# A change to a kernel

A Trainium2 kernel in Tile for eight cores. Each change is traced through the code before it is run; then its result is given, and at the end why.

## The inputs

From the reference program:

~~~python
kernel_name = 'mk_conv_seq_d4_conv_nchw256_d85dd5'
~~~

The reference program's inputs, by name, type and shape, before any split over the cores:

~~~text
x: bfloat16 [1, 256, 64, 64]
L0_conv_Wf: bfloat16 [256, 256]
L0_conv_Wg: bfloat16 [256, 256]
L0_conv_Wh: bfloat16 [256, 256]
L0_conv_Wv: bfloat16 [256, 256]
L0_conv_Wm: bfloat16 [256, 256]
L1_conv_wq: bfloat16 [32, 256]
L1_conv_bq: bfloat16 [32]
L1_conv_wk: bfloat16 [32, 256]
L1_conv_bk: bfloat16 [32]
L1_conv_wv: bfloat16 [256, 256]
L1_conv_bv: bfloat16 [256]
L1_conv_gamma: bfloat16 [1]
L2_conv_Wq: bfloat16 [256, 256]
L2_conv_bq: bfloat16 [256]
L2_conv_Wk: bfloat16 [256, 256]
L2_conv_bk: bfloat16 [256]
L2_conv_Wv: bfloat16 [256, 256]
L2_conv_bv: bfloat16 [256]
L2_conv_Wo: bfloat16 [256, 256]
L2_conv_bo: bfloat16 [256]
L3_conv_g_w: bfloat16 [128, 256]
L3_conv_g_b: bfloat16 [128]
L3_conv_theta_w: bfloat16 [128, 256]
L3_conv_theta_b: bfloat16 [128]
L3_conv_phi_w: bfloat16 [128, 256]
L3_conv_phi_b: bfloat16 [128]
L3_conv_W_w: bfloat16 [256, 128]
L3_conv_W_b: bfloat16 [256]
~~~

## The kernel

This version passes the check below.

~~~python
import concourse.bass as bass
from concourse import mybir
from concourse.kernels.custom_comms.mesh import tile_mesh_allgather_device, tile_mesh_alltoall_device
from concourse.masks import make_identity
AF = mybir.ActivationFunctionType
ALU = mybir.AluOpType
BF = mybir.dt.bfloat16
F32 = mybir.dt.float32
RG = [list(range(8))]
BANK = 2048
KEYS = [0, 1, 2, 3]
SHIFT = -24.0
def input_shard_spec():
    return {}
class Acc:
    def __init__(self, total, make):
        self.tile = None
        self.total = total
        self.done = 0
        self.make = make
        self.group = None
def when_done(accs, fn):
    g = [len(accs), fn]
    for a in accs:
        a.group = g
def mix(a, b):
    t = [((i + 0.5) / len(a), 0, x) for i, x in enumerate(a)] + [((i + 0.5) / len(b), 1, x) for i, x in enumerate(b)]
    return [x for _, _, x in sorted(t, key=lambda y: y[:2])]
class Kern:
    def __init__(self, tc, ins, outs):
        self.tc, self.nc, self.ins, self.out = tc, tc.nc, ins, outs[0]
        self.queue = []
        self.pending = []
        self.par = 0
        self.posts = []
        self.fill = []
        self.sbanks = ((0, 3), (3, 3))
        self.n = 0
        self.kv = {}
        self.ready = set()
        self.count = 0
        self.sent = {}
        self.lag = 6
        self.misc = 7
    def name(self, s):
        self.n += 1
        return f"{s}{self.n}"
    def ps(self, bank, shape, dt=F32, nm="m"):
        return self.psum.tile(shape, dt, name=self.name(nm), offset=bank * BANK)
    def sb(self, shape, dt, nm):
        return self.const.tile(shape, dt, name=nm)
    def tmp(self, shape, dt, tag, bufs=2):
        return self.work.tile(shape, dt, name=self.name(tag), tag=tag, bufs=bufs)
    def unit(self, banks):
        nc = self.nc
        S = self.ps(self.sbanks[self.par][0], [128, len(banks) * 512], nm="S")
        self.par ^= 1
        runs = []
        for b, bank in enumerate(banks):
            i = 0
            while i < len(bank):
                j = i + 1
                while j < len(bank) and bank[j]["id"] == bank[i]["id"] and bank[j]["qc"] == bank[j - 1]["qc"] + 128:
                    j += 1
                runs.append((i, b, (j - i) * 128, bank[i]))
                i = j
        for i, b, n, pc in sorted(runs, key=lambda r: (r[0], r[1])):
            o = b * 512 + i * 128
            nc.tensor.matmul(S[:, o : o + n], pc["k"], pc["q"](pc["qc"], n), start=True, stop=True)
        used = sum(len(b) for b in banks) * 128
        P = self.tmp([128, 1536], BF, "P", 7)
        nc.scalar.activation(P[:, :used], S[:, :used], AF.Exp, bias=SHIFT)
        self.pending.append([
            (P[:, b * 512 + i * 128 : b * 512 + i * 128 + 128], pc["pv"]) for b, bank in enumerate(banks) for i, pc in enumerate(bank)
        ])
        self.tick()
        for _ in range(2):
            if len(self.pending) > self.lag:
                self.pv()
        if not self.tick() and self.fill:
            self.fill.pop(0)()
    def spin(self, n, bank=None):
        t = self.ps(self.sbanks[self.par][0] if bank is None else bank, [128, 512])
        for i in range(n):
            self.nc.tensor.matmul(t[:], self.warm[:, 0:128], self.warm[:], start=True, stop=True)
    def tick(self):
        if not self.posts:
            return False
        self.posts[0][0] -= 1
        if self.posts[0][0] <= 0:
            self.posts.pop(0)[1]()
        return True
    def pv(self):
        for lhsT, (acc, (lo, hi), rhs) in self.pending.pop(0):
            if acc.tile is None:
                acc.tile = acc.make()
            acc.done += 1
            self.nc.tensor.matmul(acc.tile[:, lo:hi], lhsT, rhs, start=acc.done == 1, stop=acc.done == acc.total)
            if acc.done == acc.total and acc.group:
                acc.group[0] -= 1
                if acc.group[0] == 0:
                    acc.group[1]()
    def emit(self):
        q = self.queue
        while q and callable(q[0]):
            q.pop(0)()
        n = 0
        while n < min(self.sbanks[self.par][1], len(q)) and not callable(q[n]):
            n += 1
        u = [q.pop(0) for _ in range(n)]
        for bank in u:
            for pc in bank:
                for key in pc.get("need", ()):
                    while key not in self.ready:
                        self.step()
        if u:
            fresh = [self.count - self.sent[k] for bank in u for pc in bank for k in pc.get("need", ()) if k in self.sent]
            if fresh and min(fresh) < 2:
                self.spin(3 * (2 - min(fresh)))
            self.count += 1
            self.unit(u)
    def step(self):
        if self.posts:
            self.spin(2)
            self.posts.pop(0)[1]()
        else:
            self.pv()
    def run_queue(self):
        while self.queue:
            self.emit()
        while self.pending:
            self.pv()
        while self.posts:
            self.posts.pop(0)[1]()
    def evac_T(self, srcs, dst, bank, rows=128, eng=None):
        nc = self.nc
        pt = self.ps(bank, [128, len(srcs), rows], BF, "pt")
        for i, s in enumerate(srcs):
            nc.tensor.transpose(pt[:, i, :], s, self.ident[:rows, :rows])
        if eng is nc.scalar:
            nc.scalar.copy(dst, pt[:])
        else:
            nc.vector.tensor_copy(dst, pt[:])
    def load_w(self, key, nm, eng=None):
        o, c = self.ins[key].shape
        P = min(o, 128)
        t = self.sb([P, max(1, o // 128), c], BF, nm + "_n")
        (eng or self.nc.sync).dma_start(t[:], self.ins[key][:, :].rearrange("(k p) c -> p k c", p=P))
        return t
    def wT(self, nat, nm, bank, eng=None):
        P, ko, c = nat.shape
        t = self.sb([128, c // 128, ko * P], BF, nm + "T")
        srcs = [nat[:, k, kc * 128 : (kc + 1) * 128] for kc in range(c // 128) for k in range(ko)]
        self.evac_T(srcs, t[:].rearrange("p a (k o) -> p (a k) o", k=ko), bank, P, eng)
        return t
    def col(self, key, nm, rep=1):
        nc = self.nc
        n = self.ins[key].shape[0]
        p = min(n, 128)
        raw = self.sb([p * rep, max(1, n // 128)], BF, nm + "_r")
        for r in range(rep):
            nc.sync.dma_start(raw[r * p : (r + 1) * p, :], self.ins[key][:].rearrange("(k p) -> p k", p=p))
        def f32():
            f = self.sb([p * rep, max(1, n // 128)], F32, nm)
            nc.vector.tensor_copy(f[:], raw[:])
            return f
        return raw, f32
    def run(self):
        tc = self.tc
        with tc.sbuf_pool(name="const", bufs=1) as self.const, tc.sbuf_pool(name="work", bufs=2) as self.work, tc.psum_pool(
            name="ps", bufs=1
        ) as self.psum:
            with tc.manual_schedule(engines={mybir.EngineType.PE, mybir.EngineType.Activation, mybir.EngineType.DVE}):
                self.body()
    def body(self):
        nc, ins = self.nc, self.ins
        sb = self.sb
        Wf = self.load_w("L0_conv_Wf", "Wf", nc.scalar)
        Wg = self.load_w("L0_conv_Wg", "Wg", nc.scalar)
        pid = nc.sync.partition_id()
        xf = ins["x"][0].rearrange("c h w -> c (h w)")
        xs = sb([128, 2, 16, 32], BF, "xs")
        for kc in range(2):
            v = xf[kc * 128 : (kc + 1) * 128, :].rearrange("c (nb n) -> c nb n", n=256)
            nc.sync.dma_start(xs[:, kc], v[:, :, bass.ds(pid * 32, 32)])
        Wh = self.load_w("L0_conv_Wh", "Wh")
        xo = sb([128, 2, 4, 128], BF, "xo")
        for kc in range(2):
            v = xf[kc * 128 : (kc + 1) * 128, :].rearrange("c (p m) -> c p m", p=4)
            nc.sync.dma_start(xo[:, kc], v[:, :, bass.ds(pid * 128, 128)])
        xo = xo[:].rearrange("c k p m -> c k (p m)")
        warm = self.warm = sb([128, 512], BF, "warm")
        nc.vector.memset(warm[:].bitcast(F32), 0.0)
        self.ident = sb([128, 128], BF, "ident")
        make_identity(nc, self.ident[:])
        KZ = sb([128, 16, 256], BF, "KZ")
        QT = sb([128, 4, 8, 8, 16], BF, "QT")
        kzf = KZ[:].rearrange("p a b -> p (a b)").bitcast(F32)
        qzf = QT[:].rearrange("d p r o n -> d (p r o n)").bitcast(F32)
        nc.vector.memset(kzf[:, 0:512], 0.0)
        nc.vector.memset(qzf[:, 0:512], 0.0)
        nc.vector.memset(kzf[:, 512:2048], 0.0)
        nc.gpsimd.memset(qzf[:, 512:2048], 0.0)
        self.shift = sb([128, 1], F32, "shift")
        nc.gpsimd.memset(self.shift[:], SHIFT)
        V0 = sb([128, 2, 16, 33], BF, "V0")
        nc.gpsimd.memset(V0[:, :, :, 32:33], 1.0)
        s0 = 32.0 ** -0.5
        self.spin(4, 5)
        WfT = self.wT(Wf, "Wf", 0, nc.scalar)
        WgT = self.wT(Wg, "Wg", 1)
        self.spin(5, 5)
        def qproj(p, bank=None):
            pq = self.ps(bank or self.misc, [128, 4, 64])
            for g in range(4):
                for kc in range(2):
                    nc.tensor.matmul(pq[:, g], xs[:, kc, 4 * g : 4 * g + 4, :], WfT[:, kc, p * 64 : p * 64 + 64], start=kc == 0, stop=kc == 1)
            return pq
        def qevac(p, pq, j, hf, eng):
            dst = QT[0:32, p].rearrange("d r o (g j) -> d j (r o) g", j=4)[:, j]
            src = pq[32 * j : 32 * j + 32].rearrange("d g x -> d x g")
            if hf is not None:
                dst, src = dst[:, hf * 32 : hf * 32 + 32], src[:, hf * 32 : hf * 32 + 32]
            if eng is nc.scalar:
                nc.scalar.activation(dst, src, AF.Copy, scale=s0)
            else:
                nc.vector.tensor_scalar(dst, src, s0, None, ALU.mult)
        def qfull(p):
            pq = qproj(p)
            for j in range(4):
                qevac(p, pq, j, None, nc.vector)
        def kproj(g, bank=None):
            pk = self.ps(bank or self.misc, [128, 256])
            for kc in range(2):
                nc.tensor.matmul(pk[:], xs[:, kc, 4 * g : 4 * g + 4, :], WgT[:, kc, :], start=kc == 0, stop=kc == 1)
            return pk
        def kevac(g, pk, j, eng):
            dst, src = KZ[0:32, 4 * g + j, :], pk[32 * j : 32 * j + 32, :]
            if eng is nc.scalar:
                nc.scalar.copy(dst, src)
            else:
                nc.vector.tensor_copy(dst, src)
        W = {}
        def vprep():
            W["h"] = self.wT(Wh, "Wh", 7)
        def vproj(oc, bank):
            pv = self.ps(bank, [128, 16, 32])
            for kc in range(2):
                nc.tensor.matmul(
                    pv[:].rearrange("o a b -> o (a b)"),
                    W["h"][:, kc, oc * 128 : (oc + 1) * 128],
                    xs[:, kc].rearrange("c a b -> c (a b)"),
                    start=kc == 0, stop=kc == 1,
                )
            nc.vector.tensor_copy(V0[:, oc, :, 0:32], pv[:])
        pq = qproj(0, 6)
        pk = kproj(0, 7)
        for j in range(4):
            qevac(0, pq, j, 0, nc.scalar if j < 2 else nc.vector)
        kevac(0, pk, 0, nc.scalar)
        kevac(0, pk, 1, nc.vector)
        def pre0():
            kevac(0, pk, 2, nc.vector)
            kevac(0, pk, 3, nc.vector)
            vprep()
            for j in range(4):
                qevac(0, pq, j, 1, nc.vector)
        def pre1():
            vproj(1, 6)
            self.lag = 2
        def kmore(g):
            pk = kproj(g, 7)
            for j in range(4):
                kevac(g, pk, j, nc.vector)
        stats = sb([128, 56], F32, "stats")
        wnat = {}
        for key, nm in (
            ("L0_conv_Wv", "Wv0"), ("L0_conv_Wm", "Wm0"), ("L1_conv_wq", "wq1"), ("L1_conv_wk", "wk1"), ("L1_conv_wv", "wv1"),
        ):
            wnat[nm] = self.load_w(key, nm)
        bk1 = self.col("L1_conv_bk", "bk1", 4)
        bv1 = self.col("L1_conv_bv", "bv1")
        gr = sb([128, 1], BF, "gam_r")
        nc.sync.dma_start(gr[:], ins["L1_conv_gamma"][:].unsqueeze(0).broadcast_to([128, 1]))
        for key, nm in (
            ("L2_conv_Wq", "q2"), ("L2_conv_Wk", "k2"), ("L2_conv_Wv", "v2"), ("L2_conv_Wo", "o2"),
            ("L3_conv_theta_w", "t3"), ("L3_conv_phi_w", "p3"), ("L3_conv_g_w", "g3"), ("L3_conv_W_w", "w3"),
        ):
            wnat[nm] = self.load_w(key, nm)
        def prep_out0a():
            W["v0"] = self.wT(wnat["Wv0"], "Wv0", self.misc)
        def prep_out0b():
            t = sb([128, 2, 256], BF, "WvmT")
            pw = self.ps(self.misc, [128, 2, 256])
            for hd in range(2):
                for m in range(2):
                    nc.tensor.matmul(pw[:, hd], wnat["Wm0"][:, m, hd * 128 : (hd + 1) * 128], W["v0"][:, m, :], start=m == 0, stop=m == 1)
            nc.vector.tensor_copy(t[:], pw[:])
            W["vm"] = t
        def rep4(nm, out):
            def f():
                t = self.wT(wnat[nm], nm, self.misc)
                r = sb([128, 2, 4, 32], BF, nm + "r")
                for i in range(4):
                    nc.vector.tensor_copy(r[:, :, i, :], t[:])
                W[out] = r
            return f
        cols = {k: self.col(*a) for k, a in dict(
            bq2=("L2_conv_bq", "bq2"), bv2=("L2_conv_bv", "bv2"), bo2=("L2_conv_bo", "bo2"),
            bt3=("L3_conv_theta_b", "bt3"), bg3=("L3_conv_g_b", "bg3"), bw3=("L3_conv_W_b", "bw3"),
        ).items()}
        def prep1b():
            gm = sb([128, 1], F32, "gam")
            nc.vector.tensor_copy(gm[:], gr[:])
            gbv = sb([128, 2], F32, "gbv")
            nc.vector.tensor_scalar(gbv[:], bv1[0][:], gm[:, 0:1], None, ALU.mult)
            W["gam"], W["gbv"], W["bk1"] = gm, gbv, bk1[1]()
        def prepw(nm, out=None):
            def f():
                W[out or nm] = self.wT(wnat[nm], nm, self.misc)
            return f
        def bias_through(nm, wT, b, braw, n):
            pb = self.ps(self.misc, [128, 2])
            for ch in range(2):
                for kc in range(n):
                    nc.tensor.matmul(pb[:, ch : ch + 1], wT[:, kc, ch * 128 : (ch + 1) * 128], braw[:, kc : kc + 1], start=kc == 0, stop=kc == n - 1)
            t = sb([128, 2], F32, nm)
            nc.vector.tensor_tensor(t[:], pb[:], b[:], ALU.add)
            return t
        def prep2():
            W["bq2"] = cols["bq2"][1]()
            W["bo2"] = bias_through("bo2p", W["o2"], cols["bo2"][1](), cols["bv2"][0], 2)
        def prep3():
            W["bt3"] = cols["bt3"][1]()
            W["bo3"] = bias_through("bo3p", W["w3"], cols["bw3"][1](), cols["bg3"][0], 1)
        self.fill = [
            pre0, lambda: kmore(1), lambda: vproj(0, 6), lambda: kmore(2), pre1, lambda: None, lambda: kmore(3), lambda: None,
            prep_out0a, prep_out0b, prep1b, rep4("wq1", "q1"), rep4("wk1", "k1"), prepw("wv1", "v1"), lambda: qfull(1),
            prepw("q2"), prepw("k2"), prepw("v2"), lambda: qfull(2),
            prepw("o2"), prep2, prepw("t3"), prepw("p3"), prepw("g3"), prepw("w3"), prep3, lambda: qfull(3),
        ]
        fills = {1: 15, 2: 19, 3: 27}
        nfill = len(self.fill)
        X = {i: sb([128, 2, 512], F32, f"X{i}") for i in (1, 2, 3)}
        XB = {i: sb([128, 2, 512], BF, f"XB{i}") for i in (1, 2, 3)}
        q1 = sb([128, 512], BF, "q1t")
        q2 = sb([128, 2, 512], BF, "q2t")
        q3 = sb([128, 512], BF, "q3t")
        kv = self.kv
        for layer, nk, nv in ((1, 128, 258), (2, 256, 260), (3, 128, 130)):
            for p in KEYS:
                kv[layer, p] = sb([128, 8, nk], BF, f"gk{layer}_{p}"), sb([128, 8, nv], BF, f"gv{layer}_{p}")
        def gather(layer, p, kt, vt):
            gk, gv = kv[layer, p]
            with self.tc.collective(replica_groups=RG, shared_outs=[gk[:], gv[:]], sems=2) as cc:
                for sem, g, t in zip(cc.sems, (gk, gv), (kt, vt)):
                    cc.remote_dma_broadcast_einops(g[:], t[:], remote_sem=sem, repeat="R p f -> S p R f")
                for sem, g in zip(cc.sems, (gk, gv)):
                    cc.wait_inc(sem, 16, acquire=[g[:]])
            self.ready.add((layer, p))
            self.sent[layer, p] = self.count
        def rng(blocks):
            return slice(blocks[0] * 128, blocks[-1] * 128 + 128)
        def proj1(p):
            xb, sl = XB[1], rng([p])
            kt, vt = sb([128, 128], BF, f"k1_{p}"), sb([128, 258], BF, f"v1_{p}")
            nc.gpsimd.memset(vt[:, 256:258], 1.0)
            pp = self.ps(self.misc, [128, 384])
            for kc in range(2):
                nc.tensor.matmul(pp[:, 0:128], W["q1"][:, kc].rearrange("c a b -> c (a b)"), xb[:, kc, sl], start=kc == 0, stop=kc == 1)
            for kc in range(2):
                nc.tensor.matmul(pp[:, 128:384], xb[:, kc, sl], W["v1"][:, kc, :], start=kc == 0, stop=kc == 1)
            (nc.scalar.copy if p == 3 else nc.vector.tensor_copy)(kt[:], pp[:, 0:128])
            nc.vector.tensor_copy(vt[:, 0:256], pp[:, 128:384])
            gather(1, p, kt, vt)
        def projq1(p):
            sl = rng([p])
            pp = self.ps(self.misc, [128, 128])
            for kc in range(2):
                nc.tensor.matmul(pp[:], W["k1"][:, kc].rearrange("c a b -> c (a b)"), XB[1][:, kc, sl], start=kc == 0, stop=kc == 1)
            nc.vector.tensor_scalar(q1[:, sl], pp[:], W["bk1"][:, 0:1], None, ALU.add)
            for ch in range(2):
                nc.vector.tensor_scalar(X[1][:, ch, sl], X[1][:, ch, sl], W["gbv"][:, ch : ch + 1], None, ALU.add)
            self.ready.add(("q", 1, p))
        def proj2(p):
            sl, xb = rng([p]), XB[2]
            kt, vt = sb([128, 256], BF, f"k2_{p}"), sb([128, 260], BF, f"v2_{p}")
            vv = vt[:].rearrange("p (h e) -> p h e", e=65)
            nc.gpsimd.memset(vv[:, :, 64:65], 1.0)
            pp = self.ps(self.misc, [128, 512])
            for hp in range(2):
                for kc in range(2):
                    nc.tensor.matmul(pp[:, hp * 128 : hp * 128 + 128], W["k2"][:, kc, hp * 128 : hp * 128 + 128], xb[:, kc, sl], start=kc == 0, stop=kc == 1)
            for kc in range(2):
                nc.tensor.matmul(pp[:, 256:512], xb[:, kc, sl], W["v2"][:, kc, :], start=kc == 0, stop=kc == 1)
            nc.scalar.copy(kt[:], pp[:, 0:256])
            nc.vector.tensor_copy(vv[:, :, 0:64], pp[:, 256:512].rearrange("p (h e) -> p h e", e=64))
            gather(2, p, kt, vt)
        def projq2(blocks):
            nb, sl, xb = len(blocks), rng(blocks), XB[2]
            pp = self.ps(self.misc, [128, 2, nb * 128])
            for ch in range(2):
                for kc in range(2):
                    nc.tensor.matmul(pp[:, ch], W["q2"][:, kc, ch * 128 : ch * 128 + 128], xb[:, kc, sl], start=kc == 0, stop=kc == 1)
            for ch in range(2):
                nc.vector.tensor_scalar(q2[:, ch, sl], pp[:, ch], W["bq2"][:, ch : ch + 1], 0.125, ALU.add, ALU.mult)
            for ch in range(2):
                nc.vector.tensor_scalar(X[2][:, ch, sl], X[2][:, ch, sl], W["bo2"][:, ch : ch + 1], None, ALU.add)
            self.ready.update(("q", 2, b) for b in blocks)
        def proj3(p):
            sl, xb = rng([p]), XB[3]
            kt, vt = sb([128, 128], BF, f"k3_{p}"), sb([128, 130], BF, f"v3_{p}")
            nc.gpsimd.memset(vt[:, 128:130], 1.0)
            pp = self.ps(self.misc, [128, 256])
            for kc in range(2):
                nc.tensor.matmul(pp[:, 0:128], W["p3"][:, kc, :], xb[:, kc, sl], start=kc == 0, stop=kc == 1)
            for kc in range(2):
                nc.tensor.matmul(pp[:, 128:256], xb[:, kc, sl], W["g3"][:, kc, :], start=kc == 0, stop=kc == 1)
            nc.vector.tensor_copy(kt[:], pp[:, 0:128])
            nc.vector.tensor_copy(vt[:, 0:128], pp[:, 128:256])
            gather(3, p, kt, vt)
        def projq3(blocks):
            nb, sl, xb = len(blocks), rng(blocks), XB[3]
            pp = self.ps(self.misc, [128, nb * 128])
            for kc in range(2):
                nc.tensor.matmul(pp[:], W["t3"][:, kc, :], xb[:, kc, sl], start=kc == 0, stop=kc == 1)
            nc.vector.tensor_scalar(q3[:, sl], pp[:], W["bt3"][:, 0:1], None, ALU.add)
            for ch in range(2):
                nc.vector.tensor_scalar(X[3][:, ch, sl], X[3][:, ch, sl], W["bo3"][:, ch : ch + 1], None, ALU.add)
            self.ready.update(("q", 3, b) for b in blocks)
        def l0_banks(p, abank):
            def make():
                if p < 3:
                    self.misc = 13 - abank
                return self.ps(abank, [128, 8 * 33], nm="acc")
            acc = Acc(256, make)
            banks = []
            for half in range(2):
                for nb in range(16):
                    for oc in range(2):
                        bank = []
                        for b in range(4):
                            r = half * 4 + b
                            bank.append(dict(
                                id=(nb, oc), k=KZ[:, nb, oc * 128 : oc * 128 + 128],
                                q=lambda c, n: QT[:, p].rearrange("d r o n -> d (r o n)")[:, c : c + n], qc=r * 128,
                                pv=(acc, (r * 33, r * 33 + 33), V0[:, oc, nb, :]),
                            ))
                        banks.append(bank)
            return acc, banks
        def l0_post(p, acc):
            sl = rng([p])
            zo = sb([128, 8, 32], BF, f"zo{p}")
            d = 2 if p < 3 else 1
            zT = sb([128, 2, 128], BF, f"zT{p}")
            def s0():
                av = acc.tile[:].rearrange("q (r e) -> q r e", e=33)
                st = stats[:, p * 8 : p * 8 + 8]
                rc = self.tmp([128, 8], F32, "rc")
                nc.vector.reciprocal(rc[:], av[:, :, 32])
                z = sb([128, 8, 32], BF, f"z{p}")
                nc.vector.tensor_tensor(z[:], av[:, :, 0:32], rc[:].unsqueeze(2).broadcast_to([128, 8, 32]), ALU.mult)
                nc.vector.tensor_copy(st, rc[:])
                tile_mesh_alltoall_device(self.tc, zo[:], z[:], replica_groups=RG)
            def s1():
                zf = zo[:].rearrange("q r e -> q (r e)")
                self.evac_T([zf[:, 0:128], zf[:, 128:256]], zT[:], self.misc)
            def s2():
                pp = self.ps(self.misc, [128, 2, 128])
                for ch in range(2):
                    for kc in range(2):
                        nc.tensor.matmul(pp[:, ch], W["vm"][:, kc, ch * 128 : ch * 128 + 128], zT[:, kc, :], start=kc == 0, stop=kc == 1)
                nc.vector.tensor_tensor(XB[1][:, :, sl], pp[:], xo[:, :, sl], ALU.add)
                nc.vector.tensor_tensor(X[1][:, :, sl], pp[:], xo[:, :, sl], ALU.add)
            s0()
            self.posts += [[5 if p < 3 else 4, s1], [d, s2], [d, lambda: proj1(p)], [1, lambda: projq1(p)]]
        def l1_acc(bank):
            return Acc(32, lambda: self.ps(bank, [128, 257], nm="acc"))
        def l1_banks(accs, keys):
            pieces = [(p, r, qb) for p in keys for r in range(8) for qb in accs]
            banks = []
            for i in range(0, len(pieces), 4):
                j = len(banks) % 4
                bank = []
                for p, r, qb in pieces[i : i + 4]:
                    gk, gv = (g[:, r] for g in kv[1, p])
                    bank.append(dict(
                        need=((1, p), ("q", 1, qb)), id=(p, r), k=gk[32 * j : 32 * j + 32, :],
                        q=lambda c, n, j=j: q1[32 * j : 32 * j + 32, c : c + n], qc=qb * 128,
                        pv=(accs[qb], (0, 257), gv[:, 0:257]),
                    ))
                banks.append(bank)
            return banks
        def l1_post(qb, acc):
            sl = rng([qb])
            on = sb([128, 256], BF, self.name("on1"))
            def s0():
                t = acc.tile
                st = stats[:, 32 + qb : 33 + qb]
                rc = self.tmp([128, 8], F32, "rc")
                nc.vector.reciprocal(rc[:, 0:1], t[:, 256:257])
                nc.vector.tensor_scalar(on[:], t[:, 0:256], rc[:, 0:1], None, ALU.mult)
                nc.vector.tensor_copy(st, rc[:, 0:1])
            def s1():
                pt = self.ps(self.misc, [128, 2, 128], BF, "pt")
                for ch in range(2):
                    nc.tensor.transpose(pt[:, ch], on[:, ch * 128 : ch * 128 + 128], self.ident[:])
                nc.vector.scalar_tensor_tensor(XB[2][:, :, sl], pt[:], W["gam"][:, 0:1], X[1][:, :, sl], ALU.mult, ALU.add)
                nc.vector.scalar_tensor_tensor(X[2][:, :, sl], pt[:], W["gam"][:, 0:1], X[1][:, :, sl], ALU.mult, ALU.add)
            s0()
            self.posts += [[2, s1], [2 if qb else 1, lambda: proj2(qb)], [2, lambda: projq2([qb])]]
        def l2_acc(bank):
            return Acc(128, lambda: self.ps(bank, [128, 260], nm="acc"))
        def l2_banks(acc, qb, keys):
            banks = []
            for p in keys:
                for hp in range(2):
                    for g in range(2):
                        for hh in range(2):
                            bank = []
                            for r in range(g * 4, g * 4 + 4):
                                gk, gv = (g[:, r] for g in kv[2, p])
                                h = hp * 2 + hh
                                bank.append(dict(
                                    need=((2, p), ("q", 2, qb)), id=(hh, p, r), k=gk[64 * hh : 64 * hh + 64, hp * 128 : hp * 128 + 128],
                                    q=lambda c, n, hh=hh, hp=hp: q2[64 * hh : 64 * hh + 64, hp, c : c + n], qc=qb * 128,
                                    pv=(acc, (h * 65, h * 65 + 65), gv[:, h * 65 : h * 65 + 65]),
                                ))
                            banks.append(bank)
            return banks
        def l2_post(acc, qb):
            sl = rng([qb])
            on = sb([128, 4, 64], BF, f"on2_{qb}")
            oT = sb([128, 2, 128], BF, f"oT{qb}")
            def s0():
                av = acc.tile[:].rearrange("q (h e) -> q h e", e=65)
                st = stats[:, 36 + qb * 4 : 40 + qb * 4]
                rc = self.tmp([128, 8], F32, "rc")
                nc.vector.reciprocal(rc[:, 0:4], av[:, :, 64])
                nc.vector.tensor_tensor(on[:], av[:, :, 0:64], rc[:, 0:4].unsqueeze(2).broadcast_to([128, 4, 64]), ALU.mult)
                nc.vector.tensor_copy(st, rc[:, 0:4])
            def s1():
                of = on[:].rearrange("q h e -> q (h e)")
                self.evac_T([of[:, 0:128], of[:, 128:256]], oT[:], self.misc)
            def s2():
                pp = self.ps(self.misc, [128, 2, 128])
                for ch in range(2):
                    for kc in range(2):
                        nc.tensor.matmul(pp[:, ch], W["o2"][:, kc, ch * 128 : ch * 128 + 128], oT[:, kc, :], start=kc == 0, stop=kc == 1)
                nc.vector.tensor_tensor(XB[3][:, :, sl], pp[:], X[2][:, :, sl], ALU.add)
                nc.vector.tensor_tensor(X[3][:, :, sl], pp[:], X[2][:, :, sl], ALU.add)
            s0()
            self.posts += [[3, s1], [2, s2], [3, lambda: proj3(qb)], [1, lambda: projq3([qb])]]
        def l3_acc(bank, nb):
            return Acc(nb * 32, lambda: self.ps(bank, [128, nb * 129], nm="acc"))
        def l3_banks(acc, blocks, keys):
            pieces = []
            for p in keys:
                for r in range(8):
                    gk, gv = (g[:, r] for g in kv[3, p])
                    for i, qb in enumerate(blocks):
                        pieces.append(dict(
                            need=((3, p), ("q", 3, qb)), id=(p, r), k=gk, q=lambda c, m: q3[:, c : c + m], qc=qb * 128,
                            pv=(acc, (i * 129, i * 129 + 129), gv[:, 0:129]),
                        ))
            return [pieces[i : i + 4] for i in range(0, len(pieces), 4)]
        def l3_post(acc, blocks):
            nb, sl = len(blocks), rng(blocks)
            n = nb * 128
            on = sb([128, nb, 128], BF, self.name("on3"))
            yT = sb([128, nb, 128], BF, self.name("yT"))
            def s0():
                av = acc.tile[:].rearrange("q (i e) -> q i e", e=129)
                st = stats[:, 52 + blocks[0] : 52 + blocks[0] + nb]
                rc = self.tmp([128, 8], F32, "rc")
                nc.vector.reciprocal(rc[:, 0:nb], av[:, :, 128])
                nc.vector.tensor_tensor(on[:], av[:, :, 0:128], rc[:, 0:nb].unsqueeze(2).broadcast_to([128, nb, 128]), ALU.mult)
                nc.vector.tensor_copy(st, rc[:, 0:nb])
            def s1():
                self.evac_T([on[:, i] for i in range(nb)], yT[:], self.misc)
            def s2():
                pp = self.ps(self.misc, [128, 2, n])
                for ch in range(2):
                    nc.tensor.matmul(pp[:, ch], W["w3"][:, 0, ch * 128 : ch * 128 + 128], yT[:].rearrange("p i t -> p (i t)"), start=True, stop=True)
                of = self.out[0].rearrange("c h w -> c (h w)")
                parts = []
                for i, p in enumerate(blocks):
                    for ch in range(2):
                        xc = sb([128, 128], BF, self.name("xc"))
                        nc.vector.tensor_tensor(xc[:], pp[:, ch, i * 128 : i * 128 + 128], X[3][:, ch, rng([p])], ALU.add)
                        parts.append((sb([128, 8, 128], BF, self.name("xg")), xc, ch, p))
                with self.tc.collective(replica_groups=RG, shared_outs=[g[:] for g, _, _, _ in parts], sems=len(parts)) as cc:
                    for sem, (g, xc, _, _) in zip(cc.sems, parts):
                        cc.remote_dma_broadcast_einops(g[:], xc[:], remote_sem=sem, repeat="R p f -> S p R f")
                    for sem, (g, xc, ch, p) in zip(cc.sems, parts):
                        cc.wait_inc(sem, 16, acquire=[g[:]])
                for g, _, ch, p in parts:
                    nc.sync.dma_start(of[ch * 128 : ch * 128 + 128, p * 1024 : p * 1024 + 1024], g[:].rearrange("p r f -> p (r f)"))
            s0()
            self.posts += [[2, s1], [2, s2]]
        q = self.queue
        def filled(n):
            while nfill - len(self.fill) < n:
                self.fill.pop(0)()
        def sbanks(*b):
            self.sbanks, self.par = b, 0
        for p in range(3):
            acc, banks = l0_banks(p, (6, 7, 6)[p])
            when_done([acc], lambda p=p, acc=acc: (filled(fills[p + 1]), l0_post(p, acc)))
            q += banks
        q.append(lambda: sbanks((0, 2), (2, 2)))
        acc, banks = l0_banks(3, 4)
        when_done([acc], lambda acc=acc: l0_post(3, acc))
        a = {0: l1_acc(5), 1: l1_acc(6), 2: l1_acc(4), 3: l1_acc(5)}
        for qb in range(4):
            when_done([a[qb]], lambda qb=qb: l1_post(qb, a[qb]))
        pick = lambda *b: {i: a[i] for i in b}
        b01 = l1_banks(pick(0, 1), [0, 1, 2]) + l1_banks(pick(2), [0, 1, 2])
        q += banks[:12] + mix(banks[12:], b01[:5])
        q += b01[5:]
        for qb in range(3):
            q += l1_banks(pick(qb), [3])
        c = {0: l2_acc(6), 1: l2_acc(5), 2: l2_acc(6), 3: l2_acc(5)}
        for qb in range(4):
            when_done([c[qb]], lambda qb=qb: l2_post(c[qb], qb))
        b3 = l1_banks(pick(3), KEYS)
        q += b3 + l2_banks(c[0], 0, [0])
        q.append(lambda: sbanks((0, 3), (3, 2)))
        for keys in ([1], [2]):
            q += l2_banks(c[0], 0, keys)
        q += l2_banks(c[1], 1, [0, 1, 2])
        q += l2_banks(c[0], 0, [3])
        q += l2_banks(c[1], 1, [3])
        c01, c2, c3 = l3_acc(5, 2), l3_acc(6, 1), l3_acc(5, 1)
        c[3] = l2_acc(6)
        when_done([c[3]], lambda: l2_post(c[3], 3))
        for acc, bl in ((c01, [0, 1]), (c2, [2]), (c3, [3])):
            when_done([acc], lambda acc=acc, bl=bl: l3_post(acc, bl))
        q += l2_banks(c[2], 2, KEYS)
        q += l2_banks(c[3], 3, KEYS)
        q += l3_banks(c01, [0, 1], [0, 1])
        q += l3_banks(c01, [0, 1], [2])
        q += l3_banks(c2, [2], [0, 1, 2])
        q += l3_banks(c01, [0, 1], [3])
        q += l3_banks(c2, [2], [3])
        q += l3_banks(c3, [3], KEYS)
        self.run_queue()
class Exact(Kern):
    def run(self):
        tc = self.tc
        with tc.sbuf_pool(name="xconst", bufs=1) as self.const, tc.sbuf_pool(name="xwork", bufs=2) as self.work, tc.psum_pool(
            name="xps", bufs=1
        ) as self.psum:
            self.body()
    def attention(self, d, dv, qT, kT, v, store):
        nc = self.nc
        with self.tc.For_i(0, 32) as i:
            cols = bass.ds(i * 128, 128)
            q = self.tmp([d, 128], BF, "q")
            nc.vector.tensor_copy(q[:], qT[:, cols])
            m8 = self.tmp([128, 8], F32, "m8")
            for b in range(8):
                S = self.ps(b % 2, [128, 512])
                nc.tensor.matmul(S[:], q[:], kT[:, b * 512 : b * 512 + 512], start=True, stop=True)
                nc.vector.reduce_max(m8[:, b : b + 1], S[:], mybir.AxisListType.X)
            m = self.tmp([128, 1], F32, "m1")
            nc.vector.reduce_max(m[:], m8[:], mybir.AxisListType.X)
            hl = self.tmp([128, 2], BF, "hl")
            nc.vector.tensor_scalar(hl[:, 0:1], m[:], -1.0, None, ALU.mult)
            nc.vector.scalar_tensor_tensor(hl[:, 1:2], m[:], -1.0, hl[:, 0:1], ALU.mult, ALU.subtract)
            mr = self.tmp([2, 128], BF, "mr")
            pt = self.ps(5, [2, 128], BF)
            nc.tensor.transpose(pt[:], hl[:], self.ident[:])
            nc.vector.tensor_copy(mr[:], pt[:])
            acc = self.ps(4, [128, dv + 1])
            for b in range(8):
                S = self.ps(2 + b % 2, [128, 512])
                for j in range(4):
                    kb = 4 * b + j
                    o = S[:, j * 128 : j * 128 + 128]
                    nc.tensor.matmul(o, kT[:, kb * 128 : kb * 128 + 128], q[:], start=True, stop=False)
                    nc.tensor.matmul(o, self.ones[0:2, :], mr[:], start=False, stop=True)
                P = self.tmp([128, 512], BF, "P")
                nc.scalar.activation(P[:], S[:], AF.Exp)
                for j in range(4):
                    kb = 4 * b + j
                    nc.tensor.matmul(acc[:], P[:, j * 128 : j * 128 + 128], v(kb), start=kb == 0, stop=kb == 31)
            rc = self.tmp([128, 1], F32, "rc")
            nc.vector.reciprocal(rc[:], acc[:, dv : dv + 1])
            on = self.tmp([128, dv], BF, "on")
            nc.vector.tensor_scalar(on[:], acc[:, 0:dv], rc[:, 0:1], None, ALU.mult)
            store(on, cols)
    def linear(self, out, wT, xb, rows, bias=None, scale=None):
        nc = self.nc
        n = rows.stop - rows.start
        for b in range(8):
            pp = self.ps(6 + b % 2, [n, 512])
            for kc in range(2):
                nc.tensor.matmul(pp[:], wT[:, kc, rows], xb[:, kc, b * 512 : b * 512 + 512], start=kc == 0, stop=kc == 1)
            o = out[:, b * 512 : b * 512 + 512]
            if bias is None:
                nc.vector.tensor_copy(o, pp[:])
            else:
                nc.vector.tensor_scalar(o, pp[:], bias, scale or 1.0, ALU.add, ALU.mult)
    def values(self, V, wT, xb, rows, n):
        nc = self.nc
        for kb in range(32):
            pp = self.ps(6 + kb % 2, [128, n])
            for kc in range(2):
                nc.tensor.matmul(pp[:], xb[:, kc, kb * 128 : kb * 128 + 128], wT[:, kc, rows], start=kc == 0, stop=kc == 1)
            nc.vector.tensor_copy(V[:, kb, 0:n], pp[:])
    def residual(self, wT, n, oT, X, XB, bias=None):
        nc = self.nc
        for b in range(8):
            s = slice(b * 512, b * 512 + 512)
            for ch in range(2):
                pp = self.ps(6 + ch, [128, 512])
                for kc in range(n):
                    nc.tensor.matmul(pp[:], wT[:, kc, ch * 128 : ch * 128 + 128], oT[:, kc, s], start=kc == 0, stop=kc == n - 1)
                nc.vector.scalar_tensor_tensor(X[:, ch, s], pp[:], 0.0 if bias is None else bias[:, ch : ch + 1], X[:, ch, s], ALU.add, ALU.add)
                nc.vector.tensor_copy(XB[:, ch, s], X[:, ch, s])
    def body(self):
        nc, ins = self.nc, self.ins
        sb = self.sb
        self.ident = sb([128, 128], BF, "xident")
        make_identity(nc, self.ident[:])
        self.ones = sb([2, 128], BF, "xones")
        nc.vector.memset(self.ones[:], 1.0)
        xb = sb([128, 2, 4096], BF, "xxb")
        nc.sync.dma_start(xb[:], ins["x"][0].rearrange("(k c) h w -> c k (h w)", k=2))
        X = sb([128, 2, 4096], F32, "xX")
        nc.vector.tensor_copy(X[:], xb[:])
        qT, kT = sb([128, 4096], BF, "xqT"), sb([128, 4096], BF, "xkT")
        V = sb([128, 32, 257], BF, "xV")
        oT = sb([128, 2, 4096], BF, "xoT")
        def w(key):
            return self.wT(self.load_w(key, "x" + key), "x" + key, 5)
        def c(key):
            raw, f32 = self.col(key, "xb" + key)
            return raw, f32()
        def ones(n):
            nc.vector.memset(V[:, :, n : n + 1], 1.0)
        def to_oT(part, ch):
            def store(on, cols):
                n = on.shape[1]
                pt = self.ps(5, [n, 128], BF)
                nc.tensor.transpose(pt[:], on[:], self.ident[:])
                nc.vector.tensor_copy(oT[part : part + n, ch, cols], pt[:])
            return store
        WfT, WgT, WhT = w("L0_conv_Wf"), w("L0_conv_Wg"), w("L0_conv_Wh")
        ones(32)
        for h in range(8):
            xh = xb[:].rearrange("c k (nb n) -> c k nb n", n=256)[:, :, :, h * 32 : h * 32 + 32]
            for nb in range(16):
                for i, (wT, dst) in enumerate((
                    (WfT, qT[0:32, :].rearrange("d (o n) -> d n o", n=16)[:, nb]), (WgT, kT[0:32, nb * 256 : nb * 256 + 256]),
                )):
                    pp = self.ps(6 + i, [32, 256])
                    for kc in range(2):
                        nc.tensor.matmul(pp[:], xh[:, kc, nb], wT[:, kc, :], start=kc == 0, stop=kc == 1)
                    nc.vector.tensor_scalar(dst, pp[:], 1.0 if i else 32.0 ** -0.5, None, ALU.mult)
            for oc in range(2):
                pp = self.ps(6 + oc, [128, 16, 32])
                for kc in range(2):
                    nc.tensor.matmul(pp[:].rearrange("o a b -> o (a b)"), WhT[:, kc, oc * 128 : oc * 128 + 128], xh[:, kc], start=kc == 0, stop=kc == 1)
                nc.vector.tensor_copy(V[:].rearrange("o (nb c) e -> o c nb e", c=2)[:, oc, :, 0:32], pp[:])
            self.attention(32, 32, qT[0:32, :], kT[0:32, :], lambda kb: V[:, kb, 0:33], to_oT(32 * (h % 4), h // 4))
        Wm, WvT = self.load_w("L0_conv_Wm", "xWm"), w("L0_conv_Wv")
        vm = sb([128, 2, 256], BF, "xvm")
        for hd in range(2):
            pp = self.ps(6 + hd, [128, 256])
            for m in range(2):
                nc.tensor.matmul(pp[:], Wm[:, m, hd * 128 : hd * 128 + 128], WvT[:, m, :], start=m == 0, stop=m == 1)
            nc.vector.tensor_copy(vm[:, hd], pp[:])
        self.residual(vm, 2, oT, X, xb)
        bk, bv = c("L1_conv_bk")[1], c("L1_conv_bv")[1]
        self.linear(kT[0:32, :], w("L1_conv_wq"), xb, slice(0, 32))
        self.linear(qT[0:32, :], w("L1_conv_wk"), xb, slice(0, 32), bk[:, 0:1])
        self.values(V, w("L1_conv_wv"), xb, slice(0, 256), 256)
        ones(256)
        def store1(on, cols):
            for ch in range(2):
                to_oT(0, ch)(on[:, ch * 128 : ch * 128 + 128], cols)
        self.attention(32, 256, qT[0:32, :], kT[0:32, :], lambda kb: V[:, kb, :], store1)
        gr, gm = sb([128, 1], BF, "xgr"), sb([128, 1], F32, "xgm")
        nc.sync.dma_start(gr[:], ins["L1_conv_gamma"][:].unsqueeze(0).broadcast_to([128, 1]))
        nc.vector.tensor_copy(gm[:], gr[:])
        for ch in range(2):
            t = sb([128, 4096], F32, f"xt{ch}")
            nc.vector.tensor_scalar(t[:], oT[:, ch], bv[:, ch : ch + 1], gm[:, 0:1], ALU.add, ALU.mult)
            nc.vector.tensor_tensor(X[:, ch], X[:, ch], t[:], ALU.add)
            nc.vector.tensor_copy(xb[:, ch], X[:, ch])
        bvr, bo = self.col("L2_conv_bv", "xbv2")[0], c("L2_conv_bo")[1]
        bqr, bq = sb([64, 4], BF, "xbqr"), sb([64, 4], F32, "xbq")
        nc.sync.dma_start(bqr[:], ins["L2_conv_bq"][:].rearrange("(h p) -> p h", p=64))
        nc.vector.tensor_copy(bq[:], bqr[:])
        WqT, WkT, WvT, WoT = (w("L2_conv_W" + k) for k in "qkvo")
        ones(64)
        for h in range(4):
            rows = slice(h * 64, h * 64 + 64)
            self.linear(qT[0:64, :], WqT, xb, rows, bq[:, h : h + 1], 0.125)
            self.linear(kT[0:64, :], WkT, xb, rows)
            self.values(V, WvT, xb, rows, 64)
            self.attention(64, 64, qT[0:64, :], kT[0:64, :], lambda kb: V[:, kb, 0:65], to_oT(64 * (h % 2), h // 2))
        def through(wT, n, raw, b):
            t = sb([128, 2], F32, self.name("xbt"))
            pb = self.ps(6, [128, 2])
            for ch in range(2):
                for kc in range(n):
                    nc.tensor.matmul(pb[:, ch : ch + 1], wT[:, kc, ch * 128 : ch * 128 + 128], raw[:, kc : kc + 1], start=kc == 0, stop=kc == n - 1)
            nc.vector.tensor_tensor(t[:], pb[:], b[:], ALU.add)
            return t
        self.residual(WoT, 2, oT, X, xb, through(WoT, 2, bvr, bo))
        bt, bw, bgr = c("L3_conv_theta_b")[1], c("L3_conv_W_b")[1], self.col("L3_conv_g_b", "xbg3")[0]
        W3T = w("L3_conv_W_w")
        self.linear(qT[:], w("L3_conv_theta_w"), xb, slice(0, 128), bt[:, 0:1])
        self.linear(kT[:], w("L3_conv_phi_w"), xb, slice(0, 128))
        self.values(V, w("L3_conv_g_w"), xb, slice(0, 128), 128)
        ones(128)
        self.attention(128, 128, qT[:], kT[:], lambda kb: V[:, kb, 0:129], to_oT(0, 0))
        self.residual(W3T, 1, oT, X, xb, through(W3T, 1, bgr, bw))
        nc.sync.dma_start(self.out[0].rearrange("(k c) h w -> c k (h w)", k=2), xb[:])
def kernel(tc, ins, outs):
    Exact(tc, ins, outs).run()
~~~

## The check

Each version is built for the chip and then run in the instruction-level simulator with its race detector on. The run must end, and the outputs must be finite and agree with the reference within bounds. A version can fail by a data race, a semaphore race, a deadlock, NaN or inf, wrong values, a read of memory that it has not written, or a refusal by the build. The simulator fills memory that was never written with NaN and refuses most reads of bytes that still belong to an earlier tile. Tile gives a tile its slot at its first write; tiles of one tag take their slots in the order in which the code first writes them, while other ready work may be reordered; a deadlock over slots is found when the kernel is built. The race detector takes semaphore waits and drains, with what follows from them, as order. Queue order serves between TensorE's matmuls and transposes, except in the row-tile case below; on another engine it does not order a compute instruction's write after an earlier compute instruction's read, whatever the distance. It also counts as data races, when nothing orders them, two engines on one PSUM bank and 32-partition quadrant, reads included; two matmuls from different row tiles of one tiling mode into one bank and quadrant; and two Pool instructions in which different Q7 cores both read or both write the same 16 partitions, the cores being counted from each operand's start partition. A wait on an engine's compute instruction covers its earlier compute instructions. Most reads of SBUF or PSUM bytes last written under another tensor's name are refused, padding included.

## Change 1, to the kernel above

~~~diff
--- before.py
+++ after.py
@@ -10,6 +10,8 @@
 BANK = 2048
 KEYS = [0, 1, 2, 3]
 SHIFT = -24.0
+SAFE = (1e-25, 1e25)
+ROWS = 56 * 128 * 8
 def input_shard_spec():
     return {}
 class Acc:
@@ -589,15 +591,30 @@
                         xc = sb([128, 128], BF, self.name("xc"))
                         nc.vector.tensor_tensor(xc[:], pp[:, ch, i * 128 : i * 128 + 128], X[3][:, ch, rng([p])], ALU.add)
                         parts.append((sb([128, 8, 128], BF, self.name("xg")), xc, ch, p))
+                if 3 in blocks:
+                    parts.append((self.flags, safe_rows(), None, None))
                 with self.tc.collective(replica_groups=RG, shared_outs=[g[:] for g, _, _, _ in parts], sems=len(parts)) as cc:
                     for sem, (g, xc, _, _) in zip(cc.sems, parts):
                         cc.remote_dma_broadcast_einops(g[:], xc[:], remote_sem=sem, repeat="R p f -> S p R f")
                     for sem, (g, xc, ch, p) in zip(cc.sems, parts):
                         cc.wait_inc(sem, 16, acquire=[g[:]])
                 for g, _, ch, p in parts:
+                    if ch is None:
+                        continue
                     nc.sync.dma_start(of[ch * 128 : ch * 128 + 128, p * 1024 : p * 1024 + 1024], g[:].rearrange("p r f -> p (r f)"))
             s0()
             self.posts += [[2, s1], [2, s2]]
+        self.flags = sb([128, 8, 2], BF, "flags")
+        one = sb([128, 1], BF, "one")
+        nc.gpsimd.memset(one[:], 1.0)
+        def safe_rows():
+            a, b = sb([128, 56], F32, "gt"), sb([128, 56], F32, "both")
+            n, nb = sb([128, 1], F32, "nsafe"), sb([128, 2], BF, "nsafeb")
+            nc.vector.tensor_scalar(a[:], stats[:], SAFE[0], None, ALU.is_gt)
+            nc.vector.scalar_tensor_tensor(b[:], stats[:], SAFE[1], a[:], ALU.is_lt, ALU.mult)
+            nc.vector.reduce_sum(n[:], b[:], mybir.AxisListType.X)
+            nc.vector.tensor_copy(nb[:], n[:].broadcast_to([128, 2]))
+            return nb
         q = self.queue
         def filled(n):
             while nfill - len(self.fill) < n:
@@ -645,6 +662,12 @@
         q += l3_banks(c2, [2], [3])
         q += l3_banks(c3, [3], KEYS)
         self.run_queue()
+        pf = self.ps(6, [1, 16])
+        nc.tensor.matmul(pf[:], one[:], self.flags[:].rearrange("p r f -> p (r f)"), start=True, stop=True)
+        tot, toti = sb([1, 1], F32, "tot"), sb([1, 1], mybir.dt.int32, "toti")
+        nc.vector.reduce_sum(tot[:], pf[:], mybir.AxisListType.X)
+        nc.vector.tensor_copy(toti[:], tot[:])
+        self.nsafe = nc.values_load(toti[0:1, 0:1])
 class Exact(Kern):
     def run(self):
         tc = self.tc
@@ -821,4 +844,7 @@
         self.residual(W3T, 1, oT, X, xb, through(W3T, 1, bgr, bw))
         nc.sync.dma_start(self.out[0].rearrange("(k c) h w -> c k (h w)", k=2), xb[:])
 def kernel(tc, ins, outs):
-    Exact(tc, ins, outs).run()
+    main = Kern(tc, ins, outs)
+    main.run()
+    with tc.If(main.nsafe != 2 * ROWS):
+        Exact(tc, ins, outs).run()
~~~

### Trace

1. The hunks in order.
- Constants: `SAFE = (1e-25, 1e25)` and `ROWS = 56 * 128 * 8` = 57344.
- `l3_post`: when block 3 is in the call, a third part `(self.flags, safe_rows(), None, None)` joins the collective, and the output loop skips it.
- New tiles: `flags` [128,8,2] bf16, `one` [128,1] bf16, and in `safe_rows` the tiles `gt`, `both`, `nsafe`, `nsafeb`.
- After `run_queue`: `pf` [1,16] in PSUM bank 6, a matmul, a reduction, an int32 copy and a `values_load`.
- `kernel`: `Kern` now runs, and `Exact` runs only under `tc.If(main.nsafe != 2 * ROWS)`. So all of `Kern`, previously dead, becomes live.

2. Does the count match the constant? Writes to `stats` are `p * 8 : p * 8 + 8` for p=0..3 (0..31), `32 + qb` (32..35), `36 + qb * 4 : 40 + qb * 4` (36..51) and `52 + blocks[0]` with nb columns (52,53 then 54 then 55). That is all 56 columns. A safe row gives `n` = 56, exact in bf16. `nb` has two copies, `flags` holds 16 columns of 56, and `one` sums 128 partitions: 7168 per column, 114688 over 16. `2 * ROWS` = 114688. The sums are below 2^24, so fp32 and int32 are exact.

3. Are all stats written before `safe_rows` reads them? `safe_rows` is called in `s2` of block 3, and the last `s0` (column 55) is emitted when `c3` completes, earlier on the same DVE program order. `c01`, `c2` and every layer-2 post must be finished because block 3's keys `need` `(3, 3)`. Tile adds the semaphores for these SBUF dependencies, so column 55 is ordered.

4. Operand legality of the new lines. `tensor_scalar` and `scalar_tensor_tensor` read SBUF fp32 tiles starting at partition 0. `one` is written by a gpsimd memset into SBUF. The matmul has K=128, M=1, N=16 with bf16 operands and an fp32 output in one bank. `reduce_sum` has one PSUM input. None of these asks Pool to touch PSUM.

5. Is `flags` filled under its own name? It is in `shared_outs`, each of eight senders broadcasts 4 bytes per partition, the eight R slots cover [128,8,2], and `cc.wait_inc(sem, 16, acquire=[g[:]])` precedes the matmul on it. Semaphores: `sems=len(parts)` = 3 here, where blocks [0,1] already take 4. The `continue` avoids indexing output with None.

6. Does `pf` meet a live bank? Bank 6 was last `c2`, an accumulator of 32 matmuls read by its `s0`. `misc` becomes 7, 6, 7 through `13 - abank`, and p=3 leaves it at 7. S banks are then (0,3),(3,2), covering 0 to 4. Bank 6 is idle, and its release is tracked by Tile.

7. `Kern` start, first trips. The lag is 6, so no PV runs in units 1 to 5. Fills run one per unit: `pre0`, `kmore(1)`, `vproj(0, 6)`, `kmore(2)`, `pre1`. Unit 3 needs nb=4 (bank 8) and `kmore(1)` ran in unit 2; unit 6 needs nb=8 (bank 16) and `kmore(2)` ran in unit 4; nb=12 (bank 24) is unit 9 and `kmore(3)` is fill 7. `pre1` writes `V0` oc=1 and sets lag 2, so the first PV is in unit 6 and makes the accumulator in bank 6, after both `vproj` calls finished there. Every order holds. Rows 32..127 of `KZ` and `QT` are zeroed, so the K=128 product reads no NaN.

8. Accumulators. `start=acc.done == 1` is set on only the first matmul of a bank, though `r * 33` selects eight column groups. The Trainium skill's PSUM page says that `first_mm` clears the bits of the whole bank and that a later matmul without it overwrites where the bit is clear. The groups use disjoint columns, so this idiom is valid. Transposes and `spin` use other banks.

9. Row tiles. `l1_banks` uses row strip `32 * j` with one j per bank; a unit gives each list its own PSUM bank, and `l2_banks` likewise has one hh per bank. Could the previous S in that bank, from another row tile, overlap? The new S tile waits for the exp that read the former tile, which waited for its matmuls. So two row tiles never meet in one bank.

10. Two engines on one bank. `qevac` and `kevac` split ACT and DVE by 32j quadrants; `proj2` has `nc.scalar.copy(kt[:], pp[:, 0:256])` beside a DVE copy of columns 256:512 of the same bank. Tile serializes same-bank accesses of two engines within a tensor, which includes these reads.

11. Middle trips. When p=0's accumulator is done, `filled(15)` makes sure of `vm`, `q1`, `k1`, `v1`, `gbv`; when p=2's is done, `filled(27)` makes sure of the rest. The p=3 accumulator (bank 4) finishes before `a[2]` opens there; `a[2]` is done well before S returns to bank 4, since block 3's eight banks and eight layer-2 banks lie between. `c[2]` and `c[3]` follow one another in 6; `c01` and `c3` in 5. `step` drains posts or PVs, and the required posts come from earlier queue entries, so no cycle is seen.

12. Do names collide between `Kern` and `Exact`, both counting from 1? Const names in `Exact` carry an x; work names do not. In the passing `Exact`, three transposes and 34 projection tiles put `q` at 38 and tag `m1` at 48, giving `m148`; head 2's projections span 140 to 173, and PSUM tile 148 is also `m148`. A repeated name is therefore already accepted.

13. Values and branch. `exp(s - 24)` over 4096 keys gives a reciprocal near 6e6 for small scores, far inside `SAFE`. If a count falls short without overflow, `Exact` rewrites the output. `Kern` pools close before `Exact` pools open, so space is not summed. `bias=SHIFT` is an immediate, a form that the Trainium skill's ScalarE page times. Whether the runtime value accepts `!=` lies in the builder and is not printed.

14. Weighing: no certain fault was found. The riskiest new access is the read of `flags` by the matmul, closed by `cc.wait_inc(sem, 16, acquire=[g[:]])`. The remaining doubt lies in `Kern` going live and in builder details of the condition. The forecast is that it passes.

Verdict before the run: it passes the check (chance of passing: 77 in 100).

### Result

The version was refused by the build.

~~~text
ValueError: Not enough space for pool "work" with 21.0625 kb per partition, max_allocated=0 in MemoryType.SB. There was 20.96875 kb per partition left
Pool allocated at kernel.py:172
~~~

## Trying a fix

The build cannot place the pool "work" of Kern: it needs 21.0625 kb per partition and finds 20.96875, a lack of 96 bytes. The need is seven P tiles of 1536 bf16 (21 kb) and two rc tiles of 8 fp32 (64 bytes). The space left is what the pool const leaves. There the change adds eight tiles: "gt" and "both" at 224 bytes each, and flags, one, nsafe, nsafeb, tot and toti at 32 each after padding, 640 bytes in all. Each name keeps its own space throughout. Without them 544 bytes would be spare; the line that makes "gt" and "both" takes the largest share, 448 bytes. A repair must free at least 96 bytes. The second comparison can write over its own input a, elementwise, which drops "both" and leaves the depth of P alone.

~~~diff
--- before.py
+++ after.py
@@ -609,9 +609,9 @@
         nc.gpsimd.memset(one[:], 1.0)
         def safe_rows():
-            a, b = sb([128, 56], F32, "gt"), sb([128, 56], F32, "both")
+            a = sb([128, 56], F32, "gt")
             n, nb = sb([128, 1], F32, "nsafe"), sb([128, 2], BF, "nsafeb")
             nc.vector.tensor_scalar(a[:], stats[:], SAFE[0], None, ALU.is_gt)
-            nc.vector.scalar_tensor_tensor(b[:], stats[:], SAFE[1], a[:], ALU.is_lt, ALU.mult)
-            nc.vector.reduce_sum(n[:], b[:], mybir.AxisListType.X)
+            nc.vector.scalar_tensor_tensor(a[:], stats[:], SAFE[1], a[:], ALU.is_lt, ALU.mult)
+            nc.vector.reduce_sum(n[:], a[:], mybir.AxisListType.X)
             nc.vector.tensor_copy(nb[:], n[:].broadcast_to([128, 2]))
             return nb
~~~

Dropping "both" returns 224 bytes, so 128 bytes remain after "work" is placed. The in-place write has the same start, shape and dtype as its input, as the updates of X already have, and Tile orders the reduction after it; the count stays 114688. The remaining risk is a second fault in the newly live Kern, in its collectives or its races, which the space refusal hid. The trace found none, so a pass is likelier than not. Chance of passing: 80 in 100.

The patched version passed the check.

The run confirms that freeing the 224 bytes of "both" is enough for the pool to fit and that the in-place comparison passes; the patched version was not run on a chip. The spare 128 bytes rest on 32-byte padding and were not measured. The patch cures the fault and gives up only the separate mask tile: the count, the branch and the seven P slots stay. The printed code shows no other place that must be mended.

## Why change 1 failed

The rule comes from the message: a pool must fit in the bytes left on each partition. The names tell the class: `Exact`'s pools are `xconst` and `xwork`, so the refused one is `Kern`'s.

Before the change, `kernel` called only `Exact(tc, ins, outs).run()`. `Kern`'s pools were never opened, and the passing run had therefore never tested their total. Even without padding the new const tiles take 498 B, more than the shortfall.

On a chip. The build refuses this version, so no program exists and nothing reaches a chip.

The trace in hindsight. Step 13 stopped short: "`Kern` pools close before `Exact` pools open, so space is not summed." Sequential pools only show that the two sets do not add up. Whether `Kern`'s own set fits was never asked, although step 1 had noted that "all of `Kern`, previously dead, becomes live", which took away any assurance from the passing run.

Adding the printed `const` tiles, with weight shapes inferred from their slices and 32 B padding, gives about 191360 B. The gathered `gk`/`gv` tiles alone are 74240 B and the eight `xg` tiles 16384 B. With 21568 B for `work` the total is 212928 B. The Trainium skill's SBUF page gives about 208 KiB usable, 212992 B, so only 64 B would remain. The message implies some 160 B more in use than this sum finds, so the sum alone shows a pool at the limit; it does not fix the exact shortfall. The patched version takes 224 B off that total and passes.

Step 3 reached a true conclusion by a reason that fits only the layer-2 posts. `c01` and `c2` finish before `c3` because their banks stand earlier in `queue` and `pv` takes `pending` in order, not because block 3's keys need `(3, 3)`.

To carry over. When a change makes a previously uncalled class run, add up that class's own SBUF pools in bytes, slots times tile size included, as if every tile were new. Pools that open one after another still each have to fit.
